# A change to a kernel

A Trainium2 kernel in raw Bass. Each change is traced through the code before it is run; then its result is given, and at the end why.

## The inputs

From the reference program:

~~~python
kernel_name = 'mk_xattn_ffn_d1_seqx_r4_b8bc81'
~~~

The reference program's inputs, by name, type and shape:

~~~text
x: float32 [8, 112, 1024]
ctx_4096: float32 [8, 375, 1024]
L0_xattn_Wq: float32 [1024, 4096]
L0_xattn_Wk: float32 [1024, 512]
L0_xattn_Wv: float32 [1024, 512]
L0_xattn_Wo: float32 [4096, 1024]
L0_ffn_gate_w: float32 [1024, 8]
L0_ffn_up_w: float32 [1024, 2048]
L0_ffn_down_w: float32 [2048, 1024]
L0_ffn_fc1_w: float32 [1024, 512]
L0_ffn_fc2_w: float32 [512, 1024]
L0_ffn_expert_w: float32 [512, 512]
L0_ffn_ln_gamma: float32 [1024]
L0_ffn_ln_beta: float32 [1024]
~~~

## The kernel

This version passes the check below. Parts that the changes do not touch are left out, as marked.

~~~python
from contextlib import ExitStack
import concourse.bass as bass
from concourse import mybir
F32 = mybir.dt.float32
F32R = mybir.dt.float32r
ALU = mybir.AluOpType
ACT = mybir.ActivationFunctionType
AX = mybir.AxisListType
P = 128
B, SQ, HID = 8, 112, 1024
SC = 375
NH, NKV, D = 32, 4, 128
G = NH // NKV
INT, LAT, NE = 2048, 512, 8
KEYS = SC + SQ
KP = 488
KT = KP // 4
ROWS = B * SQ
RT = ROWS // P
PARTS = ((0, 4 * P), (4 * P, ROWS))
NK = HID // P
QC = G * SQ
QT = QC // P
QH = QC // 2
SLAB = NK * P
SCALE = float(D) ** -0.5
XT_STORED = 16 * NK * 4
FREE = 16
EPS = 1e-5
T_Q = 0
T_WO = T_Q + NH
T_FC1 = T_WO + NKV * NK
T_EXP = T_FC1 + LAT // P
T_FC2 = T_EXP + LAT // P // 2
T_FFN = T_FC2 + HID // P // 2
N_SLABS = T_FFN + 4 * NK
EDGE = 4
SLAB_AT = (2 * list(range(EDGE)) + list(range(EDGE, NH - EDGE)) + 2 * list(range(NH - EDGE, NH))
# ... lines 39 to 41 left out
P_Q3 = P_Q2 + NH - 2 * EDGE
P_WO = P_Q3 + 2 * EDGE
P_SEG2 = P_WO + (NKV - 1) * NK
P_FC1 = P_SEG2 + 2 * NK
P_EXP = P_FC1 + 2 * (LAT // P)
P_FC2 = P_EXP + LAT // P // 2
P_FFN = P_FC2 + HID // P // 2
P_SEG3 = P_FFN + 3 * NK
N_POS = P_SEG3 + 2 * NK
assert N_POS == len(SLAB_AT)
def both(what, r):
    return [(what, r, 0), (what, r, 1)]
def weave(products, between):
    return [g for j, p in enumerate(products) for g in [p] + between.get(j, [])]
# ... lines 56 to 74 left out
C_Q2 = C_SEG1 + len(SEG1)
C_Q3 = C_Q2 + 2 * (NH - 2 * EDGE)
C_KV = C_Q3 + len(SEG_Q3)
C_WO = C_KV + 8 * B
C_SEG2 = C_WO + (NKV - 1) * 2 * NK
C_FFN = C_SEG2 + len(SEG2)
C_SEG3 = C_FFN + 3 * 2 * NK
WITH_HI = ("ln", "q", "n", "fc1", "exp")
def hi_before(segment, start):
    out = [start]
    for g in segment:
        out.append(out[-1] + (g[0] in WITH_HI))
    return out
# ... lines 88 to 90 left out
H_KV = H_Q3[-1]
H_SEG2 = hi_before(SEG2, H_KV + 8 * B)
H_FFN = H_SEG2[-1]
L_FFN = 2 * (LAT // P)
def xattn_ffn(nc, x, ctxT, slabs, wkv, gate, gamma, beta, out):
    with ExitStack() as top:
        def sb(name, cols, dt=F32):
            return top.enter_context(nc.sbuf_tensor(name, [P, cols], dt))
        def sem(name):
            return top.enter_context(nc.semaphore(name))
        def sems(name, n):
            return [sem(f"{name}{j}") for j in range(n)]
        def dram(name, shape):
            return nc.dram_tensor(name, shape, F32).ap()
# ... lines 105 to 111 left out
        RA = sb("act_region", 2 * 2 * NK * KP, F32R)
        RB = sb("mid_region", 16384, F32R)
        RC = sb("slab_split", 4 * SLAB, F32R)
        RD = sb("small_region", 2048, F32R)
        RAW = sb("slab_raw", 2 * SLAB)
        FB = sb("tile_region", 4096)
        YR = sb("y_region", NK * ROWS)
# ... lines 119 to 122 left out
        def part(t, at, n):
            return t[:, at:at + n]
        def rows_hl(region, tiles):
            views, at_ = [], 0
            for first, end in PARTS:
                n = tiles * (end - first)
                views.append([part(region, at_ + l * n, n).rearrange("p (k n) -> p k n", k=tiles) for l in range(2)])
                at_ += 2 * n
            return views
        XT = rows_hl(RA, NK)
        AT = [part(RA, l * NK * ROWS, NK * ROWS).rearrange("p (g n) -> p g n", g=G) for l in range(2)]
        HT = [[part(RA, (2 * j + l) * NK * KP, NK * KP).rearrange("p (k n) -> p k n", k=NK)
               for l in range(2)] for j in range(2)]
        IN = rows_hl(RA, NK)
        PIECE = 2 * 512
        WKV = [[part(RB, (2 * j + l) * PIECE, PIECE) for l in range(2)] for j in range(8)]
        at = 0
        QB = [part(RB, at + s * 2 * QC, 2 * QC) for s in range(2)]
        at += 4 * QC
        KB = [part(RB, at + s * 2 * KP, 2 * KP) for s in range(2)]
        at += 4 * KP
        VB = [part(RB, at + s * 8 * D, 8 * D) for s in range(2)]
        assert at + 16 * D <= 8 * PIECE
        PT = [part(RB, 8 * PIECE + l * 4 * QC, 4 * QC).rearrange("p (t n) -> p t n", t=4) for l in range(2)]
        X2 = rows_hl(RB, NK)
        WS = [[part(RC, (2 * s + l) * SLAB, SLAB) for l in range(2)] for s in range(2)]
        KVST = [[part(RD, (2 * s + l) * 512, 512) for l in range(2)] for s in range(2)]
        QSTV = [part(RD, s * 1024, 1024).rearrange("p (l n) -> p l n", l=2) for s in range(2)]
        KVSTV = QSTV
        GT = [part(RD, l * NK * P, NK * P).rearrange("p (k n) -> p k n", k=NK) for l in range(2)]
        RAWS = [part(RAW, s * SLAB, SLAB) for s in range(2)]
        PRAW = [part(FB, (j % 3) * PIECE, PIECE) for j in range(8)]
        CRAW = part(FB, 0, NK * SC).rearrange("p (k n) -> p k n", k=NK)
        PR = [part(FB, i * KP, KP) for i in range(QT)]
        XIN = [part(FB, s * HID, HID) for s in range(2)]
        XN = part(FB, 2 * HID, HID)
        BETA = part(FB, 3 * HID, HID)
        RWREP = part(FB, 0, ROWS).rearrange("p (r n) -> p r n", r=RT)
        RWB = part(FB, HID, ROWS)
        LGT = part(FB, 2 * HID, ROWS)
        RELU = part(FB, 3 * HID, 512)
        SQT = part(FB, 3 * HID + 512, 512)
        GAMMA = part(FB, 0, HID)
        XB = [part(FB, (1 + s) * HID, HID) for s in range(2)]
        CEN = part(FB, 3 * HID, HID)
        X7 = YR[:, :].rearrange("p (r n) -> p r n", r=RT)
        Y = YR[:, :].rearrange("p (k n) -> p k n", k=NK)
# ... lines 170 to 179 left out
        bank = [top.enter_context(nc.psum_tensor(f"bank{j}", [P, 512], F32)) for j in range(8)]
        GB = [bank[7], bank[3], bank[4], bank[5]]
        SB, AV = bank[0:3], bank[5:7]
        order = [GB[(C_WO + j) % 4] for j in range(4)]
        LAST_USE = [j for j in range(4) if order[j] is not bank[5]]
        TB = [order[j] for j in LAST_USE]
        LAST_USE.append([j for j in range(4) if order[j] is bank[5]][0])
        def gb(c):
            return GB[c % 4]
        s_x = sems("x_loaded", RT)
        s_raw = sems("slab_loaded", 2)
        s_piece = sems("kv_piece_loaded", 3)
        s_ctx = sem("ctx_loaded")
        s_lat = sems("latents_loaded", 2)
        s_xt = sem("xt_stored")
        s_qst = sems("q_stored", 2)
        s_kvst = sems("kv_stored", 2)
        s_qk = sems("qk_loaded", 2)
        s_v = sems("v_loaded", 2)
# ... lines 199 to 210 left out
        s_ev = sem("group_taken")
# ... lines 212 to 215 left out
        s_phi = sem("piece_hi")
        s_plo = sem("piece_lo")
# ... lines 218 to 225 left out
        s_t = sem("pT_done")
        s_pth = sem("pT_hi")
        s_ptl = sem("pT_lo")
        s_av = sem("av_done")
        s_avh = sem("av_hi")
        s_avl = sem("av_lo")
# ... lines 232 to 239 left out
        block = top.enter_context(nc.Block())
        def f32(ap):
            return ap.bitcast(F32)
        def row_tile(xt, l, r, h):
            return xt[r // 4][l][:, 4 * h:4 * h + 4, (r % 4) * P:(r % 4 + 1) * P]
        @block.sync
        def _(sp):
            def load_slab(p, s, slab):
                sp.wait_ge(s_wlo, p - 1)
                sp.dma_start(RAWS[s], slabs[slab]).then_inc(s_raw[s], 16)
            def next_slab(p):
                if p + 2 < N_POS:
                    load_slab(p + 2, p % 2, SLAB_AT[p + 2])
            def next_slabs(p0, n):
                assert SLAB_AT[p0 + 2:p0 + n + 2] == list(range(SLAB_AT[p0 + 2], SLAB_AT[p0 + 2] + n))
                with sp.Fori(0, n // 2) as i:
                    for s in range(2):
                        load_slab(p0 + 2 + 2 * i + s, s, SLAB_AT[p0 + 2] + 2 * i + s)
            def load_piece(j):
                if j >= 3:
                    sp.wait_ge(s_plo, j - 2)
                sp.dma_start(PRAW[j], wkv[j]).then_inc(s_piece[j % 3], 16)
            for r in range(RT):
                sp.dma_start(X7[:, r, :], x[r * P:(r + 1) * P, :]).then_inc(s_x[r], 16)
                if r in (3, 5):
                    s = (r - 3) // 2
                    sp.dma_start(RAWS[s], slabs[s]).then_inc(s_raw[s], 16)
            for j in range(3):
                load_piece(j)
            def store_q(kv, g, h, c, slot):
                sp.wait_ge(s_ev, c + 1)
                first, end = PARTS[h]
                sp.dma_start(q_d[kv, :, :, g, first:end],
                             f32(QSTV[slot][:, :, 0:end - first])).then_inc(s_qst[slot], 16)
            def store_q_of(segment, c0, p):
                for j, g in enumerate(segment):
                    if g[0] == "q" and g[1] == p:
                        store_q(g[2] // G, g[2] % G, g[3], c0 + j, g[1] % 2)
            pieces = {3: (3, 4), 4: (5, 6), 5: (7,)}
            for p in range(2 * EDGE):
                next_slab(p)
                for j in pieces.get(p, ()):
                    load_piece(j)
                store_q_of(SEG1, C_SEG1, p)
            sp.wait_ge(s_plo, 8)
            sp.dma_start(CRAW, ctxT[0]).then_inc(s_ctx, 16)
            def q_position(p, s, m_hi, m_lo, c):
                load_slab(p + 2, s, p + 2 - EDGE)
                for h in range(2):
                    store_q(m_hi, m_lo, h, c + h, h)
            def q_heads(kv, first, n):
                for g in range(first, first + n):
                    m = kv * G + g
                    q_position(m + EDGE, g % 2, kv, g, C_Q2 + 2 * (m - EDGE))
# ... lines 294 to 302 left out
            def latents(b, j):
                for l in range(2):
                    sp.dma_start(f32(HT[j][l][:, :, SC:KEYS]), xt_d[:, l, :, bass.ds(b * SQ, SQ)]).then_inc(s_lat[j], 16)
            for p in range(P_Q3, P_WO):
                next_slab(p)
                if p == P_Q3 + EDGE:
                    sp.wait_ge(s_mm, C_Q3 + EDGE)
                    sp.wait_ge(s_xt, XT_STORED)
                    latents(0, 0)
                store_q_of(SEG_Q3, C_Q3, p)
            def kv_batch(b, j, more):
                if more:
                    sp.wait_ge(s_mm, C_KV + 8 * b)
# ... lines 316 to 329 left out
            def load_qk(kv, b, n, s):
                for l in range(2):
                    sp.dma_start(f32(QB[s])[:, l * QC:(l + 1) * QC].rearrange("p (g c) -> p g c", g=G),
                                 q_d[kv, :, l, :, bass.ds(b * SQ, SQ)]).then_inc(s_qk[s], 16)
                sp.dma_start(f32(KB[s]), k_f[n]).then_inc(s_qk[s], 16)
            def load_v(n, s):
                sp.dma_start(f32(VB[s])[0:KT, :], v_f[n]).then_inc(s_v[s], 16)
# ... lines 337 to 350 left out
            def attention_loads(kv, b, n, s):
                sp.wait_ge(s_s, QT * n)
                load_qk(kv, b, n + 1, 1 - s)
                sp.wait_ge(s_av, 2 * n)
                load_v(n + 1, 1 - s)
            def loads_of_steps(kv, b0, n_steps):
                with sp.Fori(0, n_steps // 2) as i:
                    for j in range(2):
                        b = b0 + 2 * i + j
                        attention_loads(kv, b + 2, kv * B + b + 1, 1 - j)
# ... lines 361 to 415 left out
            def slab_lo(p, s):
                pool.wait_ge(s_whi, p + 1)
                pool.tensor_tensor(WS[s][1], RAWS[s], f32(WS[s][0]), ALU.subtract).then_inc(s_wlo, 1)
            def slabs_lo(p0, n):
                with pool.Fori(0, n // 2) as i:
                    for j in range(2):
                        slab_lo(p0 + 2 * i + j, 1 - j)
            def zero_pad(j):
                for l in range(2):
                    pool.memset(f32(HT[j][l][:, :, KEYS:KP]), 0.0).then_inc(s_pad, 1)
            def ctx_lo(b, j):
                pool.wait_ge(s_chi, b + 1)
                pool.tensor_tensor(HT[j][1][:, :, 0:SC], CRAW, f32(HT[j][0][:, :, 0:SC]),
                                   ALU.subtract).then_inc(s_clo, 1)
# ... lines 430 to 448 left out
            def p_normalise(n):
                for i in range(QT):
                    pool.wait_ge(s_rec, QT * n + i + 1)
                    pool.tensor_tensor(PR[i], PR[i], rrow[:, i:i + 1].broadcast_to([P, KP]),
                                       ALU.mult).then_inc(s_pn, 1)
# ... lines 454 to 476 left out
        def _(act):
            def slab_hi(p, s, c):
                act.wait_ge(s_raw[s], 8 * p + 16 - 8 * s)
                act.wait_ge(s_mm, c)
                act.activation(WS[s][0], RAWS[s], ACT.Copy).then_inc(s_whi, 1)
            def next_hi(p0, n, c0):
                with act.Fori(0, n // 2) as i:
                    for s in range(2):
                        slab_hi(p0 + 1 + 2 * i + s, 1 - s, c0 + 4 * i + 2 * s)
            def hi(c, dst, src, scale=1.0):
                act.wait_ge(s_mm, c + 1)
                act.activation(dst, src, ACT.Copy, scale=scale).then_inc(s_hi, 1)
            def sqrt_var(r, n):
                act.wait_ge(s_agg, n + 1)
                act.activation(sd[:, r:r + 1], mv[:, r, 1:2], ACT.Sqrt, bias=eps_ap).then_inc(s_sd, 1)
            def rows_hi(xt, r, h, c):
                hi(c, row_tile(xt, 0, r, h), gb(c)[:, :].rearrange("p (k n) -> p k n", k=4))
            def q_hi(c, c_static, h, slot, freed):
                act.wait_ge(s_qst[slot], FREE + freed)
                n = PARTS[h][1] - PARTS[h][0]
                hi(c, QSTV[slot][:, 0, 0:n], gb(c_static)[:, 0:n], SCALE)
            def split_piece(j):
                act.wait_ge(s_piece[j % 3], 16 * (j // 3 + 1))
                act.activation(WKV[j][0], PRAW[j], ACT.Copy).then_inc(s_phi, 1)
            eps_ap = small[:, 208:209]
            act.wait_ge(s_link, 1)
            seen = -1
            for r in range(2):
                sqrt_var(r, r)
            for j, g in enumerate(SEG1):
# ... lines 507 to 514 left out
                else:
                    _, p, m, h = g
                    slab_hi(p + 1, (p + 1) % 2, c)
                    q_hi(c, c, h, p % 2, 16 * (p // 2))
                    if h == 1:
                        split_piece(2 * m)
                        split_piece(2 * m + 1)
            def q_positions(i):
                for s in range(2):
                    c = C_Q2 + 4 * i + 2 * s
                    slab_hi(P_Q2 + 2 * i + s + 1, 1 - s, c)
                    for h in range(2):
                        q_hi(c + h, C_Q2 + 2 * s + h, h, h, 16 * EDGE + 32 * i + 16 * s)
            act.wait_ge(s_ev, C_Q2)
            with act.Fori(0, NK) as k:
                q_positions(k)
                for h, (first, end) in enumerate(PARTS):
                    for l in range(2):
                        act.dma_start(xt_d[:, l, k, first:end], f32(XT[h][l][:, k, :])).then_inc(s_xt, 16)
            with act.Fori(NK, (NH - 2 * EDGE) // 2) as i:
                q_positions(i)
            def ctx_hi(b, j, c):
                act.wait_ge(s_ctx, 16 * (b + 1))
                act.wait_ge(s_mm, c)
                act.activation(HT[j][0][:, :, 0:SC], CRAW, ACT.Copy).then_inc(s_chi, 1)
            for j, g in enumerate(SEG_Q3):
                _, p, m, h = g
# ... lines 542 to 547 left out
            def kv_hi(b, j, before, more):
                if more:
                    ctx_hi(b + 1, 1 - j, C_KV + 8 * b)
                for u in range(8):
                    s, c = u % 2, C_KV + u
                    p, n = (P, KP) if u < 4 else (KT, 512)
                    act.wait_ge(s_kvst[s], FREE + before + [0, 0, 16, 16, 32, 32, 64, 64][u])
                    hi(C_KV + 8 * b + u, KVST[s][0][0:p, 0:n], gb(c)[0:p, 0:n])
# ... lines 556 to 562 left out
            def exp(n, i):
                act.wait_ge(s_max, QT * n + i + 1)
                act.activation(PR[i][:, 0:KEYS], SB[i % 3][:, 0:KEYS], ACT.Exp, bias=negmax[:, i:i + 1],
                               accum_out=rowsum[:, i:i + 1]).then_inc(s_exp, 1)
            def attention(n, b, scores, av):
                for i in range(QT):
                    if av:
                        act.wait_ge(s_t, QT * (n - 1) + i + 1)
                        act.activation(PT[0][0:KT, :, i * P:(i + 1) * P],
                                       TB[i % 3][0:KT, :].rearrange("p (t n) -> p t n", t=4),
                                       ACT.Copy).then_inc(s_pth, 1)
                    if scores and i >= 1:
                        exp(n, i - 1)
                if scores:
                    exp(n, QT - 1)
                if av:
                    for a in range(2):
                        act.wait_ge(s_av, 2 * (n - 1) + a + 1)
                        act.activation(AT[0][:, 4 * a:4 * a + 4, bass.ds(b * SQ, SQ)],
                                       AV[a][:, 0:QH].rearrange("p (g n) -> p g n", g=4), ACT.Copy).then_inc(s_avh, 1)
            act.wait_ge(s_zero, 2)
            attention(0, 0, True, False)
            with act.Fori(0, NKV - 1) as kv:
                with act.Fori(0, B) as b:
                    attention(kv * B + b + 1, b, True, True)
                next_hi(P_WO + kv * NK, NK, C_WO + kv * 2 * NK)
            with act.Fori(0, B - 1) as b:
                attention((NKV - 1) * B + b + 1, b, True, True)
            attention(NKV * B, B - 1, False, True)
            act.wait_ge(s_misc, 32)
            act.wait_ge(s_gz, 1)
            act.activation(GT[0][:, :, 0:NE], gate_raw[:, :].rearrange("p (k e) -> p k e", k=NK),
                           ACT.Copy).then_inc(s_phi, 1)
            seen = -1
            for j, g in enumerate(SEG2):
# ... lines 598 to 612 left out
            def up(p0, c0):
                with act.Fori(0, NK // 2) as i:
                    for s in range(2):
                        m = 2 * i + s
                        slab_hi(p0 + 1 + m, 1 - s, c0 + 2 * m)
                        for h, (first, end) in enumerate(PARTS):
                            c, n = c0 + 2 * m + h, end - first
                            act.wait_ge(s_mm, c + 1)
                            act.activation(RELU[:, 0:n], gb(C_FFN + 2 * s + h)[:, 0:n], ACT.Relu).then_inc(s_relu, 1)
                            act.wait_ge(s_ev, c + 1)
                            act.activation(IN[h][0][:, m, :], SQT[:, 0:n], ACT.Copy).then_inc(s_hi, 1)
# ... lines 624 to 632 left out
        def _(dve):
            chain = [0]
            def link(ins):
                chain[0] += 1
                ins.then_inc(s_link, 1)
                dve.wait_ge(s_link, chain[0])
            def lo(c, h, dst, src, hi_of):
                dve.wait_ge(s_hi, h + 1)
                dve.tensor_tensor(dst, src, f32(hi_of), ALU.subtract).then_inc(s_ev, 1)
            def rows_lo(xt, r, h, c, nh):
                lo(c, nh, row_tile(xt, 1, r, h), gb(c)[:, :].rearrange("p (k n) -> p k n", k=4), row_tile(xt, 0, r, h))
            def mean_var(r, n, halves):
                for h in range(2):
                    ins = dve.bn_stats(stats[:, 6 * h:6 * h + 6], halves[h])
                link(ins)
                dve.bn_aggr(mv[:, r, :], stats).then_inc(s_agg, 1)
                dve.wait_ge(s_agg, n + 1)
            def reciprocal_sd(r, n):
                dve.wait_ge(s_sd, n + 1)
                link(dve.reciprocal(rs[:, r:r + 1], sd[:, r:r + 1]))
            def normalise(r, n, dst, src):
                reciprocal_sd(r, n)
                dve.tensor_scalar(dst, src, mv[:, r, 0:1], rs[:, r:r + 1], ALU.subtract, ALU.mult).then_inc(s_xn, 1)
            link(dve.memset(small[:, 208:209], EPS))
            def piece_lo(j):
                dve.wait_ge(s_phi, j + 1)
                dve.tensor_tensor(WKV[j][1], PRAW[j], f32(WKV[j][0]), ALU.subtract).then_inc(s_plo, 1)
            def q_lo(nh, c_static, h, slot):
                n = PARTS[h][1] - PARTS[h][0]
                dve.wait_ge(s_hi, nh + 1)
                dve.scalar_tensor_tensor(out=QSTV[slot][:, 1, 0:n], in0=gb(c_static)[:, 0:n], scalar=SCALE,
                                         in1=f32(QSTV[slot][:, 0, 0:n]), op0=ALU.mult, op1=ALU.subtract).then_inc(s_ev, 1)
            def x_stats(r):
                dve.wait_ge(s_x[r], 16)
                mean_var(r, r, [X7[:, r, 0:512], X7[:, r, 512:1024]])
# ... lines 668 to 670 left out
            for j, g in enumerate(SEG1):
# ... lines 672 to 680 left out
                else:
                    _, p, m, h = g
                    q_lo(H_SEG1[j], c, h, p % 2)
                    if h == 1:
                        piece_lo(2 * m)
                        piece_lo(2 * m + 1)
            with dve.Fori(0, (NH - 2 * EDGE) // 2) as i:
                for s in range(2):
                    for h in range(2):
                        q_lo(H_Q2 + 4 * i + 2 * s + h, C_Q2 + 2 * s + h, h, h)
            for j, g in enumerate(SEG_Q3):
                q_lo(H_Q3[j], C_Q3 + j, g[3], g[1] % 2)
            with dve.Fori(0, B) as b:
                for u in range(8):
# ... lines 695 to 697 left out
            def reciprocal_sum(n, i):
                dve.wait_ge(s_exp, QT * n + i + 1)
                dve.reciprocal(rrow[:, i:i + 1], rowsum[:, i:i + 1]).then_inc(s_rec, 1)
            def max_of(n, i):
                dve.wait_ge(s_s, QT * n + i + 1)
                dve.reduce_max(negmax[:, i:i + 1], SB[i % 3][:, 0:KEYS], AX.X, negate=True).then_inc(s_max, 1)
            def attention(n, b, scores, av):
                for i in range(QT):
                    if scores and i >= 1:
                        max_of(n, i - 1)
                    if av:
                        dve.wait_ge(s_pth, QT * (n - 1) + i + 1)
                        cols = slice(i * P, (i + 1) * P)
                        dve.tensor_tensor(PT[1][0:KT, :, cols], TB[i % 3][0:KT, :].rearrange("p (t n) -> p t n", t=4),
                                          f32(PT[0][0:KT, :, cols]), ALU.subtract).then_inc(s_ptl, 1)
                    if scores and i >= 3:
                        reciprocal_sum(n, i - 3)
                if scores:
                    max_of(n, QT - 1)
                    for i in range(QT - 3, QT):
                        reciprocal_sum(n, i)
                if av:
                    for a in range(2):
                        dve.wait_ge(s_avh, 2 * (n - 1) + a + 1)
                        at_ = (slice(None), slice(4 * a, 4 * a + 4), bass.ds(b * SQ, SQ))
                        dve.tensor_tensor(AT[1][at_], AV[a][:, 0:QH].rearrange("p (g n) -> p g n", g=4),
                                          f32(AT[0][at_]), ALU.subtract).then_inc(s_avl, 1)
            def add_to_y(c, c_static, m, h):
                dve.wait_ge(s_mm, c + 1)
                cols = slice(*PARTS[h])
                dve.tensor_tensor(Y[:, m, cols], Y[:, m, cols], gb(c_static)[:, 0:PARTS[h][1] - PARTS[h][0]],
                                  ALU.add).then_inc(s_ev, 1)
            def y_slabs(c0, c_static):
                with dve.Fori(0, NK // 2) as i:
                    for s in range(2):
                        for h in range(2):
                            add_to_y(c0 + 4 * i + 2 * s + h, c_static + 2 * s + h, 2 * i + s, h)
            dve.wait_ge(s_zero, 2)
            attention(0, 0, True, False)
            with dve.Fori(0, NKV - 1) as kv:
                with dve.Fori(0, B) as b:
                    attention(kv * B + b + 1, b, True, True)
                y_slabs(C_WO + kv * 2 * NK, C_WO)
            with dve.Fori(0, B - 1) as b:
                attention((NKV - 1) * B + b + 1, b, True, True)
            attention(NKV * B, B - 1, False, True)
            dve.wait_ge(s_phi, 9)
            dve.tensor_tensor(GT[1][:, :, 0:NE], gate_raw[:, :].rearrange("p (k e) -> p k e", k=NK),
                              f32(GT[0][:, :, 0:NE]), ALU.subtract).then_inc(s_gs, 1)
            def x2_tile(c, r, h):
                cols = slice(512 * h, 512 * h + 512)
                dve.wait_ge(s_mm, c + 1)
                if h == 0:
                    dve.wait_ge(s_xin[r % 2], 16 * (r // 2 + 1))
                dve.tensor_tensor(XIN[r % 2][:, cols], XIN[r % 2][:, cols], gb(c)[:, :], ALU.add).then_inc(s_ev, 1)
                if h == 1:
                    dve.wait_ge(s_ev, c + 1)
                    mean_var(r, RT + r, [XIN[r % 2][:, 0:512], XIN[r % 2][:, 512:1024]])
                    normalise(r, RT + r, XN, XIN[r % 2])
            def routing_weights(c):
                dve.tensor_copy(lg, gb(c)[:, 0:RT * NE]).then_inc(s_ev, 1)
                dve.wait_ge(s_ev, c + 1)
                for r in range(RT):
                    ins = dve.max(top8[:, r * NE:(r + 1) * NE], lg[:, r * NE:(r + 1) * NE])
                link(ins)
                best = top8.rearrange("p (r e) -> p r e", e=NE)
                link(dve.tensor_tensor(rw.rearrange("p (r e) -> p r e", e=1), best[:, :, 0:1], best[:, :, 1:2], ALU.add))
                for s in range(2):
                    dve.wait_ge(s_x2st[s], 16 * ((RT + 1 - s) // 2))
                for r in range(RT):
                    dve.tensor_scalar(RWREP[:, r, :], ones[:, :], rw[:, r:r + 1], None, ALU.mult).then_inc(s_rw, 1)
# ... lines 769 to 804 left out
            def up(f):
                with dve.Fori(0, NK // 2) as i:
                    for s in range(2):
                        for h, (first, end) in enumerate(PARTS):
                            n, w = f * 2 * NK + 4 * i + 2 * s + h, end - first
                            dve.wait_ge(s_lo, L_FFN + n)
                            dve.wait_ge(s_relu, n + 1)
                            dve.scalar_tensor_tensor(out=SQT[:, 0:w], in0=gb(C_FFN + 2 * s + h)[:, 0:w], scalar=0.0,
                                                     in1=RELU[:, 0:w], op0=ALU.max, op1=ALU.mult).then_inc(s_ev, 1)
                            dve.wait_ge(s_hi, H_FFN + n + 1)
                            dve.tensor_tensor(IN[h][1][:, 2 * i + s, :], SQT[:, 0:w], f32(IN[h][0][:, 2 * i + s, :]),
                                              ALU.subtract).then_inc(s_lo, 1)
# ... lines 817 to 842 left out
        def _(pe):
            def bank_free(c):
                pe.wait_ge(s_ev, c - 3)
            def three(out_ap, w, a, first, last):
                pe.matmul(out_ap, w[0], a[0], start=first, stop=False)
                pe.matmul(out_ap, w[0], a[1], start=False, stop=False)
                return pe.matmul(out_ap, w[1], a[0], start=False, stop=last)
            def product(s, acts, h, k0, nk, w0, c, c_static):
                bank_free(c)
                n = PARTS[h][1] - PARTS[h][0]
                for k in range(nk):
                    w = [WS[s][l][:, (w0 + k) * P:(w0 + k + 1) * P] for l in range(2)]
                    last = three(gb(c_static)[:, 0:n], w, [acts(l, k0 + k, h) for l in range(2)], k == 0, k == nk - 1)
                last.then_inc(s_mm, 1)
            def of_parts(tiles):
                return lambda l, k, h: tiles[h][l][:, k, :]
            def of_attention(l, k, h):
                return AT[l][:, k, PARTS[h][0]:PARTS[h][1]]
            seen = [-1]
            def slab_split(p):
                if seen[0] != p:
                    seen[0] = p
                    pe.wait_ge(s_wlo, p + 1)
            def transposes(c, src):
                if c >= 4:
                    bank_free(c)
                for k in range(4):
                    last = pe.transpose(gb(c)[:, k * P:(k + 1) * P], src(k), ident[:, :])
                last.then_inc(s_mm, 1)
# ... lines 872 to 894 left out
            def wkv(which, k, l, first, n):
                return WKV[which * 4 + k // 2][l][:, (k % 2) * 512 + first:(k % 2) * 512 + first + n]
            with pe.Fori(0, B // 2) as i:
                for j in range(2):
# ... lines 899 to 902 left out
                    for u in range(8):
                        bank_free(C_KV + 8 * b + u)
                        dst = gb(C_KV + u)
                        for k in range(NK):
# ... lines 907 to 909 left out
                            else:
                                last = three(dst[0:KT, :], [HT[j][l][:, k, (u - 4) * KT:(u - 3) * KT] for l in range(2)],
                                             [wkv(1, k, l, 0, 512) for l in range(2)], k == 0, k == NK - 1)
                        last.then_inc(s_mm, 1)
            def av(s, a, ts):
                for t in ts:
                    last = three(AV[a][:, 0:QH],
                                 [VB[s][0:KT, (l * 4 + t) * D:(l * 4 + t + 1) * D] for l in range(2)],
                                 [PT[l][0:KT, t, a * QH:(a + 1) * QH] for l in range(2)], t == 0, t == 3)
                return last
            def attention(n, s, loads, scores, with_av, ev):
                for i in range(QT):
                    if with_av:
                        pe.wait_ge(s_pn, QT * (n - 1) + i + 1)
                        if i < 3 and ev is not None:
                            pe.wait_ge(s_ev, ev - 3 + LAST_USE[i])
                        if i >= 3:
                            pe.wait_ge(s_ptl, QT * (n - 1) + i - 2)
                        for t in range(4):
                            last = pe.transpose(TB[i % 3][0:KT, t * P:(t + 1) * P], PR[i][:, t * KT:(t + 1) * KT],
                                                ident[:, :])
                        last.then_inc(s_t, 1)
                    if scores:
                        if i == 0:
                            pe.wait_ge(s_qk[s], loads)
                        if i >= 3 or with_av:
                            pe.wait_ge(s_exp, QT * n + max(i - 2, 0))
                        three(SB[i % 3][:, 0:KP], [QB[s][:, l * QC + i * P:l * QC + (i + 1) * P] for l in range(2)],
                              [KB[s][:, l * KP:(l + 1) * KP] for l in range(2)], True, True).then_inc(s_s, 1)
                    if with_av:
                        if i == 5:
                            pe.wait_ge(s_v[1 - s], loads_of_v(n, s))
                            pe.wait_ge(s_ptl, QT * (n - 1) + 4)
                            pe.wait_ge(s_avl, 1 + 2 * (n - 1))
                            if ev is not None:
                                pe.wait_ge(s_ev, ev - 3 + LAST_USE[3])
                            av(1 - s, 0, [0, 1])
                        if i == 6:
                            av(1 - s, 0, [2, 3]).then_inc(s_av, 1)
                            pe.wait_ge(s_ptl, QT * n)
                            av(1 - s, 1, range(4)).then_inc(s_av, 1)
            def loads_of_v(n, s):
                return 8 * (n + 1) if s == 1 else 8 * n
            def loads_of_qk(n, s):
                return 24 * (n + 1) if s == 1 else 24 * (n + 2)
            attention(0, 0, 48, True, False, None)
            with pe.Fori(0, NKV - 1) as kv:
                with pe.Fori(0, B // 2) as i:
                    for j in range(2):
                        n = kv * B + 2 * i + j + 1
                        attention(n, 1 - j, loads_of_qk(n, 1 - j), True, True,
                                  C_WO + kv * 2 * NK if j == 0 else None)
                with pe.Fori(0, NK // 2) as i:
                    for s in range(2):
                        m = 2 * i + s
                        pe.wait_ge(s_wlo, P_WO + kv * NK + m + 1)
                        for h in range(2):
                            pe.wait_ge(s_avl, 1 + 2 * B * kv + (10, 2 * B)[h])
                            product(s, of_attention, h, 0, G, 0, C_WO + kv * 2 * NK + 2 * m + h, C_WO + 2 * s + h)
            with pe.Fori(0, B // 2 - 1) as i:
                for j in range(2):
                    n = (NKV - 1) * B + 2 * i + j + 1
                    attention(n, 1 - j, loads_of_qk(n, 1 - j), True, True, C_SEG2 if j == 0 else None)
            n = NKV * B - 1
            attention(n, 1, loads_of_qk(n, 1), True, True, None)
            attention(n + 1, 0, 0, False, True, None)
            ev_of = {}
            for j, g in enumerate(SEG2):
                c, what = C_SEG2 + j, g[0]
# ... lines 979 to 1026 left out
            def layer(p0, c0, tiles, ready):
                with pe.Fori(0, NK // 2) as i:
                    for s in range(2):
                        m = 2 * i + s
                        pe.wait_ge(s_wlo, p0 + m + 1)
                        for h in range(2):
                            if ready is not None:
                                pe.wait_ge(s_lo, ready - 1 + h)
                            product(s, of_parts(tiles), h, 0, NK, 0, c0 + 2 * m + h, C_FFN + 2 * s + h)
# ... lines 1036 to 1049 left out
def kernel(x, ctx_4096, L0_xattn_Wq, L0_xattn_Wk, L0_xattn_Wv, L0_xattn_Wo, L0_ffn_gate_w, L0_ffn_up_w,
# ... lines 1051 to 1055 left out
    def tiles(w, nk, per):
        w = np.asarray(w)
        k, m = w.shape
        a = w.reshape(k // (nk * P), nk, P, m // (per * P), per, P)
        return a.transpose(0, 3, 2, 4, 1, 5).reshape(-1, P, per * nk * P)
# ... lines 1061 to 1066 left out
    wkv = np.concatenate([np.asarray(w).reshape(4, 2, P, 512).transpose(0, 2, 1, 3).reshape(4, P, 1024)
                          for w in (L0_xattn_Wk, L0_xattn_Wv)])
    ctxT = np.asarray(ctx_4096).reshape(B, SC, NK, P).transpose(0, 3, 2, 1)
# ... lines 1070 to 1074 left out
    for name, a in laid.items():
        a = np.ascontiguousarray(a)
        arrays[f"in_{name}"] = a
        args.append(nc.dram_tensor(f"in_{name}", a.shape, mb.dt.from_np(a.dtype), kind="ExternalInput").ap())
    args.append(nc.dram_tensor("out", (ROWS, HID), mb.dt.float32, kind="ExternalOutput").ap())
# ... lines 1080 to 1083 left out
~~~

## The check

Each version is built for the chip and then run in the instruction-level simulator with its race detector on. The run must end, and the outputs must be finite and agree with the reference within bounds. A version can fail by a data race, a semaphore race, a deadlock, NaN or inf, wrong values, a read of memory that it has not written, or a refusal by the build. The simulator fills memory that was never written with NaN and refuses most reads of bytes that still belong to an earlier tile.

## Change 1, to the kernel above

~~~diff
--- before.py
+++ after.py
@@ -151,7 +151,7 @@
         KVSTV = QSTV
         GT = [part(RD, l * NK * P, NK * P).rearrange("p (k n) -> p k n", k=NK) for l in range(2)]
         RAWS = [part(RAW, s * SLAB, SLAB) for s in range(2)]
-        PRAW = [part(FB, (j % 3) * PIECE, PIECE) for j in range(8)]
+        PRAW = [part(FB, j * PIECE, PIECE) for j in range(2)]
         CRAW = part(FB, 0, NK * SC).rearrange("p (k n) -> p k n", k=NK)
         PR = [part(FB, i * KP, KP) for i in range(QT)]
         XIN = [part(FB, s * HID, HID) for s in range(2)]
@@ -188,7 +188,7 @@
             return GB[c % 4]
         s_x = sems("x_loaded", RT)
         s_raw = sems("slab_loaded", 2)
-        s_piece = sems("kv_piece_loaded", 3)
+        s_piece = sems("kv_piece_loaded", 2)
         s_ctx = sem("ctx_loaded")
         s_lat = sems("latents_loaded", 2)
         s_xt = sem("xt_stored")
@@ -240,6 +240,8 @@
         block = top.enter_context(nc.Block())
         def f32(ap):
             return ap.bitcast(F32)
+        def piece(j, l):
+            return RB[:, bass.ds((2 * j + l) * PIECE, PIECE)]
         def row_tile(xt, l, r, h):
             return xt[r // 4][l][:, 4 * h:4 * h + 4, (r % 4) * P:(r % 4 + 1) * P]
         @block.sync
@@ -255,17 +257,13 @@
                 with sp.Fori(0, n // 2) as i:
                     for s in range(2):
                         load_slab(p0 + 2 + 2 * i + s, s, SLAB_AT[p0 + 2] + 2 * i + s)
-            def load_piece(j):
-                if j >= 3:
-                    sp.wait_ge(s_plo, j - 2)
-                sp.dma_start(PRAW[j], wkv[j]).then_inc(s_piece[j % 3], 16)
             for r in range(RT):
                 sp.dma_start(X7[:, r, :], x[r * P:(r + 1) * P, :]).then_inc(s_x[r], 16)
                 if r in (3, 5):
                     s = (r - 3) // 2
                     sp.dma_start(RAWS[s], slabs[s]).then_inc(s_raw[s], 16)
-            for j in range(3):
-                load_piece(j)
+            for j in range(2):
+                sp.dma_start(PRAW[j], wkv[j]).then_inc(s_piece[j], 16)
             def store_q(kv, g, h, c, slot):
                 sp.wait_ge(s_ev, c + 1)
                 first, end = PARTS[h]
@@ -275,14 +273,11 @@
                 for j, g in enumerate(segment):
                     if g[0] == "q" and g[1] == p:
                         store_q(g[2] // G, g[2] % G, g[3], c0 + j, g[1] % 2)
-            pieces = {3: (3, 4), 4: (5, 6), 5: (7,)}
+            next_slab(0)
             for p in range(2 * EDGE):
-                next_slab(p)
-                for j in pieces.get(p, ()):
-                    load_piece(j)
+                if p + 1 < 2 * EDGE:
+                    next_slab(p + 1)
                 store_q_of(SEG1, C_SEG1, p)
-            sp.wait_ge(s_plo, 8)
-            sp.dma_start(CRAW, ctxT[0]).then_inc(s_ctx, 16)
             def q_position(p, s, m_hi, m_lo, c):
                 load_slab(p + 2, s, p + 2 - EDGE)
                 for h in range(2):
@@ -303,8 +298,12 @@
             def latents(b, j):
                 for l in range(2):
                     sp.dma_start(f32(HT[j][l][:, :, SC:KEYS]), xt_d[:, l, :, bass.ds(b * SQ, SQ)]).then_inc(s_lat[j], 16)
+            sp.wait_ge(s_plo, NK)
+            sp.dma_start(CRAW, ctxT[0]).then_inc(s_ctx, 16)
+            next_slab(P_Q3)
             for p in range(P_Q3, P_WO):
-                next_slab(p)
+                if p + 1 < P_WO:
+                    next_slab(p + 1)
                 if p == P_Q3 + EDGE:
                     sp.wait_ge(s_mm, C_Q3 + EDGE)
                     sp.wait_ge(s_xt, XT_STORED)
@@ -495,9 +494,6 @@
                 act.wait_ge(s_qst[slot], FREE + freed)
                 n = PARTS[h][1] - PARTS[h][0]
                 hi(c, QSTV[slot][:, 0, 0:n], gb(c_static)[:, 0:n], SCALE)
-            def split_piece(j):
-                act.wait_ge(s_piece[j % 3], 16 * (j // 3 + 1))
-                act.activation(WKV[j][0], PRAW[j], ACT.Copy).then_inc(s_phi, 1)
             eps_ap = small[:, 208:209]
             act.wait_ge(s_link, 1)
             seen = -1
@@ -516,21 +512,29 @@
                     _, p, m, h = g
                     slab_hi(p + 1, (p + 1) % 2, c)
                     q_hi(c, c, h, p % 2, 16 * (p // 2))
-                    if h == 1:
-                        split_piece(2 * m)
-                        split_piece(2 * m + 1)
             def q_positions(i):
                 for s in range(2):
                     c = C_Q2 + 4 * i + 2 * s
                     slab_hi(P_Q2 + 2 * i + s + 1, 1 - s, c)
                     for h in range(2):
                         q_hi(c + h, C_Q2 + 2 * s + h, h, h, 16 * EDGE + 32 * i + 16 * s)
-            act.wait_ge(s_ev, C_Q2)
-            with act.Fori(0, NK) as k:
-                q_positions(k)
+            def q_with_piece(i, j, more):
+                k = 2 * i + j
+                act.wait_ge(s_piece[j], 16 * (i + 1))
+                act.activation(piece(k, 0), PRAW[j], ACT.Copy).then_inc(s_phi, 1)
                 for h, (first, end) in enumerate(PARTS):
                     for l in range(2):
                         act.dma_start(xt_d[:, l, k, first:end], f32(XT[h][l][:, k, :])).then_inc(s_xt, 16)
+                q_positions(k)
+                if more:
+                    act.wait_ge(s_plo, k + 1)
+                    act.dma_start(PRAW[j], wkv[k + 2]).then_inc(s_piece[j], 16)
+            act.wait_ge(s_ev, C_Q2)
+            with act.Fori(0, NK // 2 - 1) as i:
+                for j in range(2):
+                    q_with_piece(i, j, True)
+            for j in range(2):
+                q_with_piece(NK // 2 - 1, j, False)
             with act.Fori(NK, (NH - 2 * EDGE) // 2) as i:
                 q_positions(i)
             def ctx_hi(b, j, c):
@@ -564,7 +568,11 @@
                 act.wait_ge(s_max, QT * n + i + 1)
                 act.activation(PR[i][:, 0:KEYS], SB[i % 3][:, 0:KEYS], ACT.Exp, bias=negmax[:, i:i + 1],
                                accum_out=rowsum[:, i:i + 1]).then_inc(s_exp, 1)
-            def attention(n, b, scores, av):
+            def av_hi(n, b, a):
+                act.wait_ge(s_av, 2 * n + a + 1)
+                act.activation(AT[0][:, 4 * a:4 * a + 4, bass.ds(b * SQ, SQ)],
+                               AV[a][:, 0:QH].rearrange("p (g n) -> p g n", g=4), ACT.Copy).then_inc(s_avh, 1)
+            def attention(n, b, scores, av, pending=True):
                 for i in range(QT):
                     if av:
                         act.wait_ge(s_t, QT * (n - 1) + i + 1)
@@ -573,22 +581,25 @@
                                        ACT.Copy).then_inc(s_pth, 1)
                     if scores and i >= 1:
                         exp(n, i - 1)
+                    if av and pending and i == 3:
+                        av_hi(n - 2, b - 1, 1)
                 if scores:
                     exp(n, QT - 1)
                 if av:
-                    for a in range(2):
-                        act.wait_ge(s_av, 2 * (n - 1) + a + 1)
-                        act.activation(AT[0][:, 4 * a:4 * a + 4, bass.ds(b * SQ, SQ)],
-                                       AV[a][:, 0:QH].rearrange("p (g n) -> p g n", g=4), ACT.Copy).then_inc(s_avh, 1)
+                    av_hi(n - 1, b, 0)
             act.wait_ge(s_zero, 2)
             attention(0, 0, True, False)
             with act.Fori(0, NKV - 1) as kv:
-                with act.Fori(0, B) as b:
+                attention(kv * B + 1, 0, True, True, False)
+                with act.Fori(1, B) as b:
                     attention(kv * B + b + 1, b, True, True)
+                av_hi(kv * B + B - 1, B - 1, 1)
                 next_hi(P_WO + kv * NK, NK, C_WO + kv * 2 * NK)
-            with act.Fori(0, B - 1) as b:
+            attention((NKV - 1) * B + 1, 0, True, True, False)
+            with act.Fori(1, B - 1) as b:
                 attention((NKV - 1) * B + b + 1, b, True, True)
             attention(NKV * B, B - 1, False, True)
+            av_hi(NKV * B - 1, B - 1, 1)
             act.wait_ge(s_misc, 32)
             act.wait_ge(s_gz, 1)
             act.activation(GT[0][:, :, 0:NE], gate_raw[:, :].rearrange("p (k e) -> p k e", k=NK),
@@ -654,9 +665,6 @@
                 reciprocal_sd(r, n)
                 dve.tensor_scalar(dst, src, mv[:, r, 0:1], rs[:, r:r + 1], ALU.subtract, ALU.mult).then_inc(s_xn, 1)
             link(dve.memset(small[:, 208:209], EPS))
-            def piece_lo(j):
-                dve.wait_ge(s_phi, j + 1)
-                dve.tensor_tensor(WKV[j][1], PRAW[j], f32(WKV[j][0]), ALU.subtract).then_inc(s_plo, 1)
             def q_lo(nh, c_static, h, slot):
                 n = PARTS[h][1] - PARTS[h][0]
                 dve.wait_ge(s_hi, nh + 1)
@@ -681,13 +689,18 @@
                 else:
                     _, p, m, h = g
                     q_lo(H_SEG1[j], c, h, p % 2)
-                    if h == 1:
-                        piece_lo(2 * m)
-                        piece_lo(2 * m + 1)
-            with dve.Fori(0, (NH - 2 * EDGE) // 2) as i:
+            def q_positions(i):
                 for s in range(2):
                     for h in range(2):
                         q_lo(H_Q2 + 4 * i + 2 * s + h, C_Q2 + 2 * s + h, h, h)
+            with dve.Fori(0, NK // 2) as i:
+                for j in range(2):
+                    k = 2 * i + j
+                    dve.wait_ge(s_phi, k + 1)
+                    dve.tensor_tensor(piece(k, 1), PRAW[j], f32(piece(k, 0)), ALU.subtract).then_inc(s_plo, 1)
+                    q_positions(k)
+            with dve.Fori(NK, (NH - 2 * EDGE) // 2) as i:
+                q_positions(i)
             for j, g in enumerate(SEG_Q3):
                 q_lo(H_Q3[j], C_Q3 + j, g[3], g[1] % 2)
             with dve.Fori(0, B) as b:
@@ -701,7 +714,12 @@
             def max_of(n, i):
                 dve.wait_ge(s_s, QT * n + i + 1)
                 dve.reduce_max(negmax[:, i:i + 1], SB[i % 3][:, 0:KEYS], AX.X, negate=True).then_inc(s_max, 1)
-            def attention(n, b, scores, av):
+            def av_lo(n, b, a):
+                dve.wait_ge(s_avh, 2 * n + a + 1)
+                at_ = (slice(None), slice(4 * a, 4 * a + 4), bass.ds(b * SQ, SQ))
+                dve.tensor_tensor(AT[1][at_], AV[a][:, 0:QH].rearrange("p (g n) -> p g n", g=4),
+                                  f32(AT[0][at_]), ALU.subtract).then_inc(s_avl, 1)
+            def attention(n, b, scores, av, pending=True):
                 for i in range(QT):
                     if scores and i >= 1:
                         max_of(n, i - 1)
@@ -710,6 +728,8 @@
                         cols = slice(i * P, (i + 1) * P)
                         dve.tensor_tensor(PT[1][0:KT, :, cols], TB[i % 3][0:KT, :].rearrange("p (t n) -> p t n", t=4),
                                           f32(PT[0][0:KT, :, cols]), ALU.subtract).then_inc(s_ptl, 1)
+                    if av and pending and i == 3:
+                        av_lo(n - 2, b - 1, 1)
                     if scores and i >= 3:
                         reciprocal_sum(n, i - 3)
                 if scores:
@@ -717,11 +737,7 @@
                     for i in range(QT - 3, QT):
                         reciprocal_sum(n, i)
                 if av:
-                    for a in range(2):
-                        dve.wait_ge(s_avh, 2 * (n - 1) + a + 1)
-                        at_ = (slice(None), slice(4 * a, 4 * a + 4), bass.ds(b * SQ, SQ))
-                        dve.tensor_tensor(AT[1][at_], AV[a][:, 0:QH].rearrange("p (g n) -> p g n", g=4),
-                                          f32(AT[0][at_]), ALU.subtract).then_inc(s_avl, 1)
+                    av_lo(n - 1, b, 0)
             def add_to_y(c, c_static, m, h):
                 dve.wait_ge(s_mm, c + 1)
                 cols = slice(*PARTS[h])
@@ -735,12 +751,16 @@
             dve.wait_ge(s_zero, 2)
             attention(0, 0, True, False)
             with dve.Fori(0, NKV - 1) as kv:
-                with dve.Fori(0, B) as b:
+                attention(kv * B + 1, 0, True, True, False)
+                with dve.Fori(1, B) as b:
                     attention(kv * B + b + 1, b, True, True)
+                av_lo(kv * B + B - 1, B - 1, 1)
                 y_slabs(C_WO + kv * 2 * NK, C_WO)
-            with dve.Fori(0, B - 1) as b:
+            attention((NKV - 1) * B + 1, 0, True, True, False)
+            with dve.Fori(1, B - 1) as b:
                 attention((NKV - 1) * B + b + 1, b, True, True)
             attention(NKV * B, B - 1, False, True)
+            av_lo(NKV * B - 1, B - 1, 1)
             dve.wait_ge(s_phi, 9)
             dve.tensor_tensor(GT[1][:, :, 0:NE], gate_raw[:, :].rearrange("p (k e) -> p k e", k=NK),
                               f32(GT[0][:, :, 0:NE]), ALU.subtract).then_inc(s_gs, 1)
@@ -917,10 +937,26 @@
                                  [VB[s][0:KT, (l * 4 + t) * D:(l * 4 + t + 1) * D] for l in range(2)],
                                  [PT[l][0:KT, t, a * QH:(a + 1) * QH] for l in range(2)], t == 0, t == 3)
                 return last
-            def attention(n, s, loads, scores, with_av, ev):
+            def av_first(n, s, ts):
+                if ts[0] == 0:
+                    pe.wait_ge(s_v[s], loads_of_v(n, s))
+                    pe.wait_ge(s_ptl, QT * n + 4)
+                    pe.wait_ge(s_avl, 1 + 2 * n)
+                last = av(s, 0, ts)
+                if ts[-1] == 3:
+                    last.then_inc(s_av, 1)
+            def av_second(n, s, ts):
+                if ts[0] == 0:
+                    pe.wait_ge(s_ptl, QT * (n + 1))
+                last = av(s, 1, ts)
+                if ts[-1] == 3:
+                    last.then_inc(s_av, 1)
+            def attention(n, s, scores, with_av, ev=None, pending=True):
                 for i in range(QT):
                     if with_av:
                         pe.wait_ge(s_pn, QT * (n - 1) + i + 1)
+                        if i == 0 and pending:
+                            pe.wait_ge(s_ptl, QT * (n - 1))
                         if i < 3 and ev is not None:
                             pe.wait_ge(s_ev, ev - 3 + LAST_USE[i])
                         if i >= 3:
@@ -931,34 +967,28 @@
                         last.then_inc(s_t, 1)
                     if scores:
                         if i == 0:
-                            pe.wait_ge(s_qk[s], loads)
+                            pe.wait_ge(s_qk[s], 24 * (n + 1) if s == 1 else 24 * (n + 2))
                         if i >= 3 or with_av:
                             pe.wait_ge(s_exp, QT * n + max(i - 2, 0))
                         three(SB[i % 3][:, 0:KP], [QB[s][:, l * QC + i * P:l * QC + (i + 1) * P] for l in range(2)],
                               [KB[s][:, l * KP:(l + 1) * KP] for l in range(2)], True, True).then_inc(s_s, 1)
-                    if with_av:
-                        if i == 5:
-                            pe.wait_ge(s_v[1 - s], loads_of_v(n, s))
-                            pe.wait_ge(s_ptl, QT * (n - 1) + 4)
-                            pe.wait_ge(s_avl, 1 + 2 * (n - 1))
-                            if ev is not None:
-                                pe.wait_ge(s_ev, ev - 3 + LAST_USE[3])
-                            av(1 - s, 0, [0, 1])
-                        if i == 6:
-                            av(1 - s, 0, [2, 3]).then_inc(s_av, 1)
-                            pe.wait_ge(s_ptl, QT * n)
-                            av(1 - s, 1, range(4)).then_inc(s_av, 1)
+                    if with_av and pending and i in (0, 2):
+                        av_second(n - 2, s, [i, i + 1])
+                    if with_av and i in (4, 6):
+                        if i == 4 and ev is not None:
+                            pe.wait_ge(s_ev, ev - 3 + LAST_USE[3])
+                        av_first(n - 1, 1 - s, [i - 4, i - 3])
             def loads_of_v(n, s):
-                return 8 * (n + 1) if s == 1 else 8 * n
-            def loads_of_qk(n, s):
-                return 24 * (n + 1) if s == 1 else 24 * (n + 2)
-            attention(0, 0, 48, True, False, None)
+                return 8 * (n + 2) if s == 0 else 8 * (n + 1)
+            attention(0, 0, True, False)
             with pe.Fori(0, NKV - 1) as kv:
-                with pe.Fori(0, B // 2) as i:
+                n = kv * B
+                attention(n + 1, 1, True, True, C_WO + kv * 2 * NK, False)
+                with pe.Fori(0, B // 2 - 1) as i:
                     for j in range(2):
-                        n = kv * B + 2 * i + j + 1
-                        attention(n, 1 - j, loads_of_qk(n, 1 - j), True, True,
-                                  C_WO + kv * 2 * NK if j == 0 else None)
+                        attention(n + 2 + 2 * i + j, j, True, True)
+                attention(n + B, 0, True, True)
+                av_second(n + B - 1, 1, range(4))
                 with pe.Fori(0, NK // 2) as i:
                     for s in range(2):
                         m = 2 * i + s
@@ -966,13 +996,13 @@
                         for h in range(2):
                             pe.wait_ge(s_avl, 1 + 2 * B * kv + (10, 2 * B)[h])
                             product(s, of_attention, h, 0, G, 0, C_WO + kv * 2 * NK + 2 * m + h, C_WO + 2 * s + h)
+            n = (NKV - 1) * B
+            attention(n + 1, 1, True, True, C_SEG2, False)
             with pe.Fori(0, B // 2 - 1) as i:
                 for j in range(2):
-                    n = (NKV - 1) * B + 2 * i + j + 1
-                    attention(n, 1 - j, loads_of_qk(n, 1 - j), True, True, C_SEG2 if j == 0 else None)
-            n = NKV * B - 1
-            attention(n, 1, loads_of_qk(n, 1), True, True, None)
-            attention(n + 1, 0, 0, False, True, None)
+                    attention(n + 2 + 2 * i + j, j, True, True)
+            attention(n + B, 0, False, True)
+            av_second(n + B - 1, 1, range(4))
             ev_of = {}
             for j, g in enumerate(SEG2):
                 c, what = C_SEG2 + j, g[0]
~~~

### Trace

**Step 1. The hunks in order.**
- `PRAW` and `s_piece` shrink from three slots to two, FB columns 0..2047.
- `piece(j, l)` is a new register-addressed view of RB at `(2*j+l)*PIECE`.
- SP: `load_piece` goes and two piece loads stay. `next_slab(p + 1)` now runs before the stores of p. The first CRAW load moves to just before the Q3 loop.
- ACT: the piece split moves into Q2 (`q_with_piece`), along with the `xt_d` stores and refill DMAs.
- ACT attention: `av_hi` is separate, and half 1 of a step is taken at i == 3 of the next step.
- DVE: the piece lo moves into Q2, and `av_lo` is staggered like `av_hi`.
- PE: `av_first` runs at i = 4, 6, and `av_second(n - 2)` at i = 0, 2 or flushed after the last step. `loads_of_v` and the loops are rewritten.

**Step 2. Piece ring.** Pieces 0 and 1 bring each `s_piece[j]` to 16. At k = 0, ACT waits for 16, writes `piece(0,0)` and raises `s_phi` to 1. DVE waits 1, writes `piece(0,1)` and raises `s_plo` to 1. ACT then waits `s_plo >= k + 1` before loading `wkv[2]` into `PRAW[0]`, so both readers are finished. At k = 3 (i=1, j=1) the wait is 32, met by `wkv[3]`. The dynamic loop covers k = 0..5 and loads pieces 2..7; k = 6, 7 wait 64 and load nothing. SP's first DMA and ACT's later ones share a semaphore, but each later one is issued only after the previous count was waited for. Final `s_phi` is 8, so the later `dve.wait_ge(s_phi, 9)` still means the gate.

**Step 3. Can this exchange deadlock?** DVE does the lo of piece k before `q_positions(k)`, and ACT does the hi before its own. ACT's wait for `s_plo` at the end therefore depends on nothing after it. Trips k = 0..7 plus `Fori(NK, 12)` give 12 pairs, the 24 Q2 positions.

**Step 4. Names and legality of `piece`.** For j = 7, l = 1 it starts at 15*1024 and ends at 16384, the width of RB. That is exactly `WKV[7][1]`, so PE's static names see the same bytes. The operands are SBUF, 4-byte, at multiples of 4, which the Trainium skill's SBUF page requires of an operand start. ACT writes F32R and DVE reads it through `f32`, as before.

**Step 5. CRAW over PRAW.** CRAW covers FB columns 0..2999. Its load follows `sp.wait_ge(s_plo, NK)`, so every piece has landed and been read. The context split on ACT and Pool depends on `s_ctx`, so a KV product ordered after that context also follows the pieces. PE's exact waits there (899 to 902) are left out.

**Step 6. xt stores.** They now precede `q_positions(k)`, but still follow `act.wait_ge(s_ev, C_Q2)`, when all SEG1 lo results are done. Four stores of 16 over 8 trips give 512 = `XT_STORED`.

**Step 7. Does SP's earlier slab load block a store somebody needs?** Before the store of p, SP waits `s_wlo >= p + 2`, the split of slab p+1. ACT issues `slab_hi(p+1)` before `q_hi` of p, after `q_hi` of p-1, whose slot needs only the store of p-3. At p = 0, slab 1 is split without any store; at p = 6, slab 7 needs the store of 3. The call before the loop and the loop issue `next_slab` 0..7, then `q_position(8)` loads slab 10. In Q3 the set P_Q3..P_WO-1 is issued once each. `next_slab(P_Q3)` needs slab 32, split at the last Q2 position. ACT's Q3 lines are partly left out, but the context load precedes these waits. The RAWS guard itself is unchanged.

**Step 8. PE trips.** QT = 7, QH = 448. For kv = 0: n = 1 with slot 1, then 2..7 with slots 0,1,..., then 8 with slot 0, then `av_second(7, 1)`. For kv = 3: 25, 26..31, 32 without scores, then `av_second(31, 1)`. `s_av` increments stay in the order first(0), second(0), first(1). V of step 0 is waited for at 16, step 1 at 16, step 2 at 32 and step 31 at 256, matching one load of 16 per slot use. Q and K: 48 for n = 0 and 1, 96 for n = 2, three loads each.

**Step 9. PT has one buffer: does the delayed half get overwritten?** `av_second(n-2)` reads columns 448..895, tiles 3..6. In step n ACT writes tiles 0..2 (columns 0..383) freely. Tile 3 starts at 384 and needs the `s_t` of the i = 3 transposes, issued after `av_second` [2, 3] at i = 2. The skill's TensorE page states that matmuls start and complete in program order, so the read is over. DVE's tile follows `s_pth`. `av_first` reads columns 0..447, and tile 0 of the next step waits for a later transpose. Closed.

**Step 10. VB slots.** SP's call n waits `s_av >= 2n` before loading V(n+1) over V(n-1). That count is second(n-1), now at i = 2 of step n+1. Is it circular? That step needs Q and K of n+1, which the same call issued before waiting. V(n+1) is wanted only in step n+2. At n = 8 the count 16 comes from the flush, before the WO products, so slabs are not needed. SP's boundary lines are left out.

**Step 11. PSUM.** TB[0] at i = 0 was last used by tile 6. The new `pe.wait_ge(s_ptl, QT * (n - 1))` covers it, and the flush covers the non-pending start. Bank 6: `av_second(n-2)` follows `av_first(n-2)`, which waited `s_avl >= 1 + 2(n-2)`, including lo of second(n-3). Bank 5: `av_first(n)` waits `1 + 2n`, past lo of first(n-1). The extra 1 must be an initial increment, since the old n = 1 wait was 1 before any lo. Each open AV group has its own bank, and transposes and scores use others, so no `first_mm` clears its bits. `ev` waits are needed only at the first step of each kv; bank 5's `LAST_USE[3]` wait stands before `av_first`.

**Step 12. Cycle at i = 4?** PE's `av_first(n-1)` needs lo of second(n-2), on DVE at i = 3. It needs ACT's `av_hi` after `exp(n, 2)`, which needs `max_of(n, 2)`, earlier on DVE's i = 3. PE has issued scores 2 and transposes 3 by then. Scores 4 need only two exps. No cycle. For n = 32, without scores, the same branches run.

**Step 13. AT and WO.** Step n with b writes half 1 at b-1; b = 1 gives column 0, the final flush column 784..895. Flush hi and lo come before `next_hi` and `y_slabs`, so the h = 1 wait `1 + 16*kv + 16` is met. At h = 0 the count 10 still means batches 0..4, as the lo order is unchanged. The next kv's AT writes wait on an `s_av` issued after the products. On bank 5 the first product's wait and the order of lo results are unchanged; every later product follows the full count.

**Step 14. Weighing.** No printed line leads to a fault. The riskiest access is the delayed `av_second` read of the single PT beside the rewrite of tile 3; the `s_t` wait for the i = 3 transposes closes it. Remaining risk lies in left-out lines around the Q3 and kv boundaries. The forecast is a pass.

Verdict before the run: it passes the check (chance of passing: 87 in 100).

### Result

The version passed the check.

## Why change 1 passed

A near version failed with a data race:

~~~text
PsumBankConflict: PSUM bank conflict (core 0): Activation READ(bank4) and the earlier PE WRITE(bank4) both use PSUM bank 4, partitions 0-31, and nothing orders them: the earlier instruction is PE instruction #3214 and engine Activation is only synchronized with PE instructions through #3201.
Prior Instruction I-5445 :  PE Matmult out=[dt.float32@bank4_set+384:[[512, 122], [1, 128]]] in=[dt.float32@ident_set:[[128, 128], [1, 128]], dt.float32@tile_region_set+366:[[4096, 128], [1, 122]]] start_tensor_calc=True stop_tensor_calc=True is_transpose=True tile_size=(128, 128) tile_position=(0, 0)  update:S[pT_done]++1
[cut]
~~~

From that version to this one (the hunks that bear on the fault; 12 others are left out):

~~~diff
--- before.py
+++ after.py
@@ -950,4 +956,6 @@
                     if with_av:
                         pe.wait_ge(s_pn, QT * (n - 1) + i + 1)
+                        if i == 0 and pending:
+                            pe.wait_ge(s_ptl, QT * (n - 1))
                         if i < 3 and ev is not None:
                             pe.wait_ge(s_ev, ev - 3 + LAST_USE[i])
~~~

The easiest place to break is the reuse of `TB[0]` across steps. Tile 6 uses `TB[6 % 3]`, and the next step's `i == 0` transposes write the same bank. The old `attention` waited `pe.wait_ge(s_ptl, QT * n)` before its last AV half, inside the same step. The change defers that half, and its wait in `av_second` comes after the `i == 0` transposes. The added `if i == 0 and pending: pe.wait_ge(s_ptl, QT * (n - 1))` stands ahead of them, so ACT's copy and DVE's subtract of tile 6 are finished.

The near version differs at this point by lacking that wait. Its message names the `i == 0` transpose: the source at offset 366 is `PR[0]`, t = 3, and the output is in bank 4. ACT is ordered only through #3201. If waits are not numbered, 3 score matmuls, 6 of `av_first` and 4 transposes lead from #3201 to #3214, so the unordered read is likely ACT's copy of tile 6. The `s_pn` wait does not help, because PR[0]'s exp precedes that copy on ACT.

The rule is in the message and in the Trainium skill's PSUM page: two engines on one bank and quadrant need ordering. Overwriting unread data is a hazard too. The non-pending starts after the first are covered by the flush's `s_ptl` wait; the first, at n = 1, has no earlier tile 6. The chip was not run.

The trace in hindsight. The forecast was right. Step 11 decided it: it names tile 6 as the last user of `TB[0]` and the new `s_ptl` wait as the closing line, which the near run confirms. Step 14 ranks the PT rewrite as riskiest; the near run points to the TB reuse. The recounts agree: `s_plo` loads pieces 2 to 7, `s_xt` reaches 512, V waits are 16, 16, 32 and 256, and `s_avl` is 17 at kv = 0. Steps 5, 7 and 10 rested partly on left-out lines (PE's KV waits, ACT's Q3 lines, SP's kv boundary). The pass settles those doubts for the simulator only.

To carry over. When the last consumer of a step is deferred into the next one, list every buffer that its wait also protected, here among them the transpose bank of tile 6, and check that an equal wait still stands before the next step's first write.
